# A change to a kernel

A Trainium2 kernel in Tile for eight cores. Each change is traced through the code before it is run; then its result is given, and at the end why.

## The inputs

From the reference program:

~~~python
kernel_name = 'mk_decoder_postln_d1_seqx_r4_31ab53'
~~~

The reference program's inputs, by name, type and shape, before any split over the cores:

~~~text
x: bfloat16 [4, 512, 512]
ctx_2048: bfloat16 [4, 512, 512]
L0_attn_ln_g: bfloat16 [512]
L0_attn_ln_b: bfloat16 [512]
L0_attn_Wq: bfloat16 [512, 512]
L0_attn_bq: bfloat16 [512]
L0_attn_Wk: bfloat16 [512, 512]
L0_attn_bk: bfloat16 [512]
L0_attn_Wv: bfloat16 [512, 512]
L0_attn_bv: bfloat16 [512]
L0_attn_Wo: bfloat16 [512, 512]
L0_attn_bo: bfloat16 [512]
L0_ffn_router_weight: bfloat16 [512, 64]
L0_ffn_gate_proj: bfloat16 [64, 512, 192]
L0_ffn_up_proj: bfloat16 [64, 512, 192]
L0_ffn_down_proj: bfloat16 [64, 192, 512]
~~~

## The kernel

This version passes the check below. Lines that stand in the diff are not repeated here, as marked.

~~~python
import numpy as np
import concourse.bass as bass
import concourse.tile as tile
from concourse import mybir
BF = mybir.dt.bfloat16
F16 = mybir.dt.float16
F32 = mybir.dt.float32
I32 = mybir.dt.int32
U32 = mybir.dt.uint32
ALU = mybir.AluOpType
AF = mybir.ActivationFunctionType
AX = mybir.AxisListType.X
GROUPS = [list(range(8))]
NEG = -1.0e9
SCALE = 1.0 / float(np.sqrt(32.0))
def input_shard_spec():
    b = ("core_a", "core_b")
    e = ("core_a", "core_b", "hbm")
    return {
        "x": (b, None, None),
        "ctx_2048": (b, None, None),
        "L0_ffn_gate_proj": (e, None, None),
        "L0_ffn_up_proj": (e, None, None),
        "L0_ffn_down_proj": (e, None, None),
    }
def _consts():
    p = np.arange(128)
    ident = np.eye(128)
    tri = np.where(p[None, :] <= p[:, None], 0.0, NEG)
    ustrict = (p[:, None] < p[None, :]) * 1.0
    ones = np.ones((128, 128))
    cb = np.concatenate([ident, tri, ustrict, ones], axis=1)
    iota16 = np.tile(np.arange(16.0), (128, 1))
    rowp1 = np.zeros((128, 16))
    for bb in range(4):
        for blk in range(4):
            a = 0 if blk < 2 else 1
            h = {0: 0, 1: 1, 2: 1, 3: 0}[blk]
            rowp1[:, bb * 4 + blk] = a * 1024 + (2 * bb + h) * 128 + p + 1
    rmat = ((p[:, None] % 16) % 8 == p[None, :] // 16) * 1.0
    emask = np.zeros((128, 8, 2))
    emask[p, p // 16, (p % 16) // 8] = 1.0
    lomask = (np.arange(16)[None, :] == (p % 16)[:, None]) * 1.0
    ch = np.concatenate([iota16, rowp1, rmat, emask.reshape(128, -1), lomask], axis=1)
    trash = (2049.0 + p)[:, None]
    return cb.astype(np.float32), ch.astype(np.float32), trash.astype(np.float32)
def kernel(tc, ins, outs):
# ... lines 48 to 66 stand in the diff
        wk = es.enter_context(tc.sbuf_pool(name="wk", bufs=2))
        es_at = contextlib.ExitStack()
# ... lines 69 to 160 stand in the diff
            tp = pa("tpx")
            for i in range(4):
# ... lines 163 to 169 stand in the diff
        cbp = po("cbp", [128, 12])
        for i, w_ in enumerate((wq, wkk, wv)):
            for m in range(4):
# ... lines 173 to 185 stand in the diff
                kp = pb("kp")
                cols = slice(128 * m, 128 * (m + 1))
                for k in range(4):
                    nc.tensor.matmul(kp[:, 0:512], wkk[:, k, cols], xh[:, k, :], start=(k == 0), stop=False)
                    nc.tensor.matmul(kp[:, 0:512], wkk[:, k, cols], xl[:, k, :], start=False, stop=(k == 3))
                for k in range(4):
# ... lines 192 to 208 stand in the diff
                nc.tensor.matmul(vp[:], xh[:, k, 128 * i:128 * (i + 1)], wv[:, k, :], start=(k == 0), stop=False)
                nc.tensor.matmul(vp[:], xl[:, k, 128 * i:128 * (i + 1)], wv[:, k, :], start=False, stop=(k == 3))
# ... lines 211 to 294 stand in the diff
            nc.vector.tensor_scalar(bvr[:, 1, m, :], bvr[:, 0, m, :], -1.0, bcol[:, 8 + m:9 + m], ALU.mult, ALU.add)
        cps = pa("cps")
        for m in range(4):
# ... lines 298 to 356 stand in the diff
                nc.tensor.transpose(tq[:, k, :], x2f[:, a, k::4], id32[:])
            nc.scalar.copy(x2T[:, :, 128 * a:128 * (a + 1)], tq[:])
        wt = W.tile([128, 2, 64], BF, name="wt")
        for a in range(2):
            lp = po("lp", [128, 64])
            for k in range(4):
                nc.tensor.matmul(lp[:], x2T[:, k, 128 * a:128 * (a + 1)], wr32[:, k, :], start=(k == 0), stop=(k == 3))
            lg = wk.tile([128, 64], F32, tag="lg", bufs=2, name="lg")
            nc.vector.tensor_copy(lg[:], lp[:])
            m8 = wk.tile([128, 8], F32, tag="m8", bufs=2, name="m8")
            nc.vector.max(m8[:], lg[:])
            nm = wk.tile([128, 1], F32, tag="nm", bufs=2, name="nm")
            nc.vector.tensor_scalar_mul(nm[:], m8[:, 0:1], -1.0)
            ex = wk.tile([128, 64], F32, tag="ex", bufs=2, name="ex")
            nc.scalar.activation(out=ex[:], in_=lg[:], func=AF.Exp, bias=nm[:, 0:1])
            nc.vector.tensor_scalar_max(ex[:], ex[:], 1e-30)
            sm = wk.tile([128, 1], F32, tag="sm", bufs=2, name="sm")
            em = wk.tile([128, 64], F32, tag="em", bufs=2, name="em")
            nc.vector.scalar_tensor_tensor(em[:], lg[:], m8[:, 7:8], ex[:], ALU.is_ge, ALU.mult, accum_out=sm[:])
            nc.vector.reciprocal(sm[:], sm[:])
            nc.vector.tensor_scalar_mul(wt[:, a, :], em[:], sm[:, 0:1])
        wall = W.tile([128, 8, 2, 64], BF, name="wall")
        with tc.collective(replica_groups=GROUPS, shared_outs=[wall[:], xg[:, :]], sems=3) as cc:
            i1 = cc.remote_dma_broadcast_einops(wall[:].rearrange("p r a e -> p r (a e)"), wt[:].rearrange("p a e -> p (a e)"),
                                                remote_sem=cc.sems[0], repeat="R p f -> S p R f")
            incs = []
            for a in range(2):
                incs.append(cc.remote_dma_broadcast_einops(xg[1024 * a:1024 * (a + 1), :], x2[:, a, :], remote_sem=cc.sems[1 + a],
                                                           repeat="R p d -> S (R p) d"))
            cc.wait_inc(cc.sems[0], i1, acquire=[wall[:]])
            for a in range(2):
                cc.wait_inc(cc.sems[1 + a], incs[a], acquire=[xg[1024 * a:1024 * (a + 1), :]])
        es_at.close()
        MO = es.enter_context(tc.sbuf_pool(name="mo", bufs=1, reuse_waits="tile"))
        pidv = nc.vector.partition_id()
        wl = W.tile([128, 16, 8], F16, name="wl")
        wv4 = wall[:].rearrange("p (b h) a e -> p b h a e", h=2)
        wlv = wl[:].rearrange("p (b k) e -> p b k e", k=4)
        for bk, (hh, a) in enumerate(((0, 0), (1, 0), (1, 1), (0, 1))):
            nc.vector.tensor_copy(wlv[:, :, bk, :], wv4[:, :, hh, a, bass.ds(pidv * 8, 8)])
        mk = W.tile([128, 16, 8], BF, name="mk")
        for bk, (hh, a) in enumerate(((0, 0), (1, 0), (1, 1), (0, 1))):
            nc.vector.tensor_scalar(mk[:].rearrange("p (b k) e -> p b k e", k=4)[:, :, bk, :], wv4[:, :, hh, a, bass.ds(pidv * 8, 8)], 0.0, None, ALU.is_gt)
        pp = pa("pos")
        nc.tensor.matmul(pp[:, 0:128], ustr, mk[:].rearrange("p c e -> p (c e)"), start=True, stop=False)
        for c in range(15):
            nc.tensor.matmul(pp[:, 8 * (c + 1):128].rearrange("p (c e) -> p c e", e=8), ones,
                             mk[:, c:c + 1, :].to_broadcast([128, 15 - c, 8]), start=False, stop=(c == 14))
        pm = W.tile([128, 128], F32, name="pm")
        nc.vector.scalar_tensor_tensor(pm[:], mk[:].rearrange("p c e -> p (c e)"), -4096.0, pp[:, 0:128], ALU.mult, ALU.add)
        pi = W.tile([128, 128], I32, name="pi")
        nc.vector.tensor_scalar_add(pi[:], pm[:], 4096.0)
        hi_i = W.tile([128, 128], I32, name="hi_i")
        nc.vector.tensor_single_scalar(hi_i[:], pi[:], 4, ALU.arith_shift_right)
        lo_i = W.tile([128, 128], I32, name="lo_i")
        nc.vector.tensor_single_scalar(lo_i[:], pi[:], 15, ALU.bitwise_and)
        hf = W.tile([128, 128], F16, name="hf")
        nc.vector.tensor_copy(hf[:], hi_i[:])
        lf = W.tile([128, 128], F16, name="lf")
        nc.vector.tensor_copy(lf[:], lo_i[:])
        H = MO.tile([128, 128, 16], F16, name="H")
        it = iota16.rearrange("p (o s) -> p o s", o=1).to_broadcast([128, 128, 16])
        nc.vector.tensor_tensor(H[:], hf[:].unsqueeze(2).to_broadcast([128, 128, 16]), it, ALU.is_equal)
        L = MO.tile([128, 128, 16], F16, name="L")
        nc.vector.tensor_tensor(L[:], lf[:].unsqueeze(2).to_broadcast([128, 128, 16]), it, ALU.is_equal)
        RW = MO.tile([128, 16, 2, 128], F16, name="RW")
        nc.vector.tensor_tensor(RW[:, :, 0, :], L[:].rearrange("p (c e) s -> p c (e s)", c=16), rowp1.unsqueeze(2).to_broadcast([128, 16, 128]), ALU.mult)
        for c in range(16):
            nc.vector.tensor_tensor(RW[:, c, 1, :].rearrange("p (e s) -> p e s", e=8), L[:, 8 * c:8 * c + 8, :],
                                    wl[:, c, :].unsqueeze(2).to_broadcast([128, 8, 16]), ALU.mult)
        D = pa("D")
        Hc = H[:].rearrange("p (c e) s -> p c (e s)", c=16)
        for c in range(16):
            nc.tensor.matmul(D[:, 0:256], Hc[:, c, :], RW[:, c, :, :].rearrange("p f s -> p (f s)"), start=(c == 0), stop=(c == 15))
        E2 = MO.tile([128, 2, 8, 2, 16], F16, name="E2")
        for f in range(2):
            nc.vector.tensor_tensor(E2[:, f], D[:, 128 * f:128 * f + 128].rearrange("p (e o s) -> p e o s", e=8, o=1).to_broadcast([128, 8, 2, 16]),
                                    emask.unsqueeze(3).to_broadcast([128, 8, 2, 16]), ALU.mult)
        S2 = pa("S2")
        nc.tensor.matmul(S2[:], rmat, E2[:].rearrange("p f e b s -> p (f e b s)"), start=True, stop=True)
        E3 = MO.tile([128, 32, 16], F32, name="E3")
        nc.vector.tensor_tensor(E3[:], S2[:].rearrange("p (x s) -> p x s", s=16), lomask.rearrange("p (o s) -> p o s", o=1).to_broadcast([128, 32, 16]), ALU.mult)
        S = W.tile([128, 32], F32, name="S")
        nc.vector.reduce_sum(S[:], E3[:], axis=AX)
        gidx = W.tile([128, 16], U32, name="gidx")
        nc.vector.tensor_scalar(gidx[:], S[:, 0:16], -1.0, 0.0, ALU.add, ALU.max)
        tz = W.tile([128, 16], F32, name="tz")
        nc.vector.tensor_scalar(tz[:], S[:, 0:16], 0.0, trash[:, 0:1], ALU.is_equal, ALU.mult)
        sidx = W.tile([128, 16], U32, name="sidx")
        nc.vector.scalar_tensor_tensor(sidx[:], S[:, 0:16], -1.0, tz[:], ALU.add, ALU.add)
        for q in range(4):
# ... lines 448 to 454 stand in the diff
                                                 in_offset=bass.IndirectOffsetOnAxis(ap=gidx[:, 2 * e + b:2 * e + b + 1], axis=0))
                    for k in range(4):
                        nc.tensor.transpose(tp[:, k, 128 * b:128 * (b + 1)], xs[:, k::4], ident)
                xeT = MO.tile([128, 4, 256], BF, tag="xeT", bufs=4, name="xeT")
                nc.vector.tensor_copy(xeT[:], tp[:])
                xeTs.append(xeT)
            gp = pb("gp")
            rp_ = pa("rp")
            for j in range(2):
                e = 2 * q + j
                for w_, off in ((gw, 0), (uw, 512)):
                    for k in range(4):
                        nc.tensor.matmul(gp[:, off + 256 * j:off + 256 * j + 256], w_[:, e, k, 0:128], xeTs[j][:, k, :], start=(k == 0), stop=(k == 3))
            for j in range(2):
                e = 2 * q + j
                for w_, off in ((gw, 0), (uw, 256)):
                    for k in range(4):
                        nc.tensor.matmul(rp_[64 * j:64 * j + 64, off:off + 256], w_[:, e, k, 128:192], xeTs[j][:, k, :], start=(k == 0), stop=(k == 3))
            s0 = MO.tile([128, 512], BF, tag="s0", bufs=2, name="s0")
            nc.scalar.activation(out=s0[:], in_=gp[:, 0:512], func=AF.Silu)
            h0 = MO.tile([128, 512], BF, tag="h0", bufs=2, name="h0")
            nc.vector.tensor_tensor(h0[:], s0[:], gp[:, 512:1024], ALU.mult)
            s1 = MO.tile([128, 256], BF, tag="s1", bufs=2, name="s1")
            nc.scalar.activation(out=s1[:], in_=rp_[:, 0:256], func=AF.Silu)
            h1 = MO.tile([128, 256], BF, tag="h1", bufs=2, name="h1")
            nc.vector.tensor_tensor(h1[:], s1[:], rp_[:, 256:512], ALU.mult)
            for j in range(2):
                e = 2 * q + j
                for b in range(2):
                    yp = po("yp2", [128, 512])
                    nc.tensor.matmul(yp[:], h0[:, 256 * j + 128 * b:256 * j + 128 * b + 128], d0[:, e, :], start=True, stop=False)
                    nc.tensor.matmul(yp[:], h1[64 * j:64 * j + 64, 128 * b:128 * b + 128], d1[64 * j:64 * j + 64, q, :], start=False, stop=True)
                    ys = MO.tile([128, 512], BF, tag="ys", bufs=6, name="ys")
                    nc.scalar.activation(out=ys[:], in_=yp[:], func=AF.Copy, scale=S[:, 16 + 2 * e + b:17 + 2 * e + b])
                    nc.gpsimd.indirect_dma_start(out=pg[:, :], out_offset=bass.IndirectOffsetOnAxis(ap=sidx[:, 2 * e + b:2 * e + b + 1], axis=0),
                                                 in_=ys[:], in_offset=None, compute_op=ALU.add)
        part = MO.tile([128, 2, 8, 512], BF, name="part")
        with tc.collective(replica_groups=GROUPS, shared_outs=[part[:]], sems=2) as cc:
            incs = []
            for a in range(2):
                incs.append(cc.remote_dma_broadcast_einops(part[:, a], pg[1024 * a:1024 * (a + 1), :], remote_sem=cc.sems[a],
                                                           rearrange="R (S p) d -> S p R d"))
            for a in range(2):
                cc.wait_inc(cc.sems[a], incs[a], acquire=[part[:, a]])
        xo = MO.tile([128, 2, 512], BF, name="xo")
        for a in range(2):
            yp = pa("yf")
            for r in range(8):
# ... lines 503 to 509 stand in the diff
            incs = []
            for a in range(2):
                incs.append(cc.remote_dma_broadcast_einops(fin[:, a], xo[:, a, :], remote_sem=cc.sems[a], repeat="R p d -> S p R d"))
            for a in range(2):
                cc.wait_inc(cc.sems[a], incs[a], acquire=[fin[:, a]])
        for a in range(2):
            fv = fin[:, a].rearrange("p (b h) d -> p b h d", h=2)
            for hh in range(2):
                bk = (hh if a == 0 else 3 - hh) * 128
                eng = nc.sync if hh == 0 else nc.scalar
                eng.dma_start(out=out[:, bk:bk + 128, :].rearrange("b t d -> t b d"), in_=fv[:, :, hh, :])
~~~

## The check

Each version is built for the chip and then run in the instruction-level simulator with its race detector on. The run must end, and the outputs must be finite and agree with the reference within bounds. A version can fail by a data race, a semaphore race, a deadlock, NaN or inf, wrong values, a read of memory that it has not written, or a refusal by the build. The simulator fills memory that was never written with NaN and refuses most reads of bytes that still belong to an earlier tile. Tile gives a tile its slot at its first write; tiles of one tag take their slots in the order in which the code first writes them, while other ready work may be reordered; a deadlock over slots is found when the kernel is built. The race detector takes semaphore waits and drains, with what follows from them, as order. Queue order serves between TensorE's matmuls and transposes, except in the row-tile case below; on another engine it does not order a compute instruction's write after an earlier compute instruction's read, whatever the distance. It also counts as data races, when nothing orders them, two engines on one PSUM bank and 32-partition quadrant, reads included; two matmuls from different row tiles of one tiling mode into one bank and quadrant; and two Pool instructions in which different Q7 cores both read or both write the same 16 partitions, the cores being counted from each operand's start partition. A wait on an engine's compute instruction covers its earlier compute instructions. Most reads of SBUF or PSUM bytes last written under another tensor's name are refused, padding included.

## Change 1, to the kernel above

~~~diff
--- before.py
+++ after.py
@@ -48,19 +48,18 @@
     nc = tc.nc
     out = outs[0]
     cb_np, ch_np, trash_np = _consts()
-    ksel = np.zeros((3, 16, 512), np.float32)
-    ksel[0] = 1.0
-    ksel[1, :, 128:256] = 1.0
-    ksel[2, :, 384:512] = 1.0
-    qsel = np.zeros((8, 2, 16, 256), np.float32)
+    aux = np.zeros((8, 3, 16, 768), np.float32)
+    aux[:, 0, :, 256:768] = 1.0
+    aux[:, 1, :, 384:512] = 1.0
+    aux[:, 2, :, 640:768] = 1.0
     for c in range(8):
-        qsel[c, 0, :, 0:128] = NEG if c % 2 == 0 else 0.0
-        qsel[c, 1, :, 128:256] = 0.0 if c % 2 == 0 else NEG
+        aux[c, 1, :, 0:128] = NEG if c % 2 == 0 else 0.0
+        aux[c, 2, :, 128:256] = 0.0 if c % 2 == 0 else NEG
+    import ml_dtypes
     cb_d = nc.inline_tensor(cb_np, name="cst_b")
     ch_d = nc.inline_tensor(ch_np, name="cst_h")
     tr_d = nc.inline_tensor(trash_np, name="cst_t")
-    ks_d = nc.inline_tensor(ksel, name="cst_k")
-    qs_d = nc.inline_tensor(qsel, name="cst_q")
+    ax_d = nc.inline_tensor(aux.astype(ml_dtypes.bfloat16), name="cst_a")
     import contextlib
     with contextlib.ExitStack() as es:
         W = es.enter_context(tc.sbuf_pool(name="w", bufs=1))
@@ -69,92 +68,82 @@
         AT = es_at.enter_context(tc.sbuf_pool(name="at", bufs=1))
         ps = es.enter_context(tc.psum_pool(name="ps", bufs=1))
         def pa(name, shape=(128, 512), dt=F32):
-            return ps.tile(list(shape), dt, tag="a", bufs=2, name=name)
+            return ps.tile(list(shape), dt, tag="a", bufs=3, name=name)
         def pb(name):
             return ps.tile([128, 1024], F32, tag="b", bufs=2, name=name)
         def po(name, shape, dt=F32):
             return ps.tile(list(shape), dt, tag="o", bufs=1, name=name)
-        def pt(name, shape, dt=BF):
-            return ps.tile(list(shape), dt, tag="t", bufs=1, name=name)
+        PE_ORDER = {mybir.EngineType.PE}
         pid = nc.sync.partition_id()
         h = pid % 2
         blk = [h * 128, (1 - h) * 128, (3 - h) * 128, (2 + h) * 128]
         xk = AT.tile([128, 4, 512], BF, name="xk")
         for i in range(4):
             nc.sync.dma_start(out=xk[:, i, :], in_=ins["x"][0, bass.ds(blk[i], 128), :])
+        id32 = W.tile([128, 128], F32, name="id32")
+        nc.scalar.dma_start(out=id32[:], in_=cb_d[:, 0:128])
+        gb = W.tile([128, 2, 4], BF, name="gb")
+        nc.scalar.dma_start(out=gb[:, 0, :], in_=ins["L0_attn_ln_g"][:].rearrange("(p k) -> p k", k=4))
+        nc.scalar.dma_start(out=gb[:, 1, :], in_=ins["L0_attn_ln_b"][:].rearrange("(p k) -> p k", k=4))
+        def wload(name, eng, pat="(p k) n -> p k n"):
+            t = AT.tile([128, 4, 512], BF, tag=name, name=name)
+            kw = {"k": 4} if "(p k)" in pat else {"m": 4}
+            eng.dma_start(out=t[:], in_=ins[name][:, :].rearrange(pat, **kw))
+            return t
         cb = W.tile([128, 512], BF, name="cb")
         nc.gpsimd.dma_start(out=cb[:], in_=cb_d[:, :])
         ident, tri, ustr, ones = (cb[:, 128 * i:128 * (i + 1)] for i in range(4))
-        id32 = W.tile([128, 128], F32, name="id32")
-        nc.scalar.dma_start(out=id32[:], in_=cb_d[:, 0:128])
-        def wload(name, eng, pat="(p k) n -> p k n"):
-            t = AT.tile([128, 4, 512], BF, name=name)
-            kw = {"k": 4} if "(p k)" in pat else {"m": 4}
-            eng.dma_start(out=t[:], in_=ins[name][:, :].rearrange(pat, **kw))
-            return t
-        gb = W.tile([128, 2, 4], BF, name="gb")
-        nc.scalar.dma_start(out=gb[:, 0, :], in_=ins["L0_attn_ln_g"][:].rearrange("(p k) -> p k", k=4))
-        nc.scalar.dma_start(out=gb[:, 1, :], in_=ins["L0_attn_ln_b"][:].rearrange("(p k) -> p k", k=4))
         wkk = wload("L0_attn_Wk", nc.scalar)
         wq = wload("L0_attn_Wq", nc.scalar)
         brow = AT.tile([12, 128], BF, name="brow")
         for i, n in enumerate(("bq", "bk", "bv")):
-            nc.scalar.dma_start(out=brow[4 * i:4 * i + 4, :], in_=ins["L0_attn_" + n][:].rearrange("(m p) -> m p", m=4))
+            nc.gpsimd.dma_start(out=brow[4 * i:4 * i + 4, :], in_=ins["L0_attn_" + n][:].rearrange("(m p) -> m p", m=4))
         wv = wload("L0_attn_Wv", nc.scalar)
-        kst = AT.tile([128, 16, 512], BF, name="kst")
-        qst = AT.tile([128, 16, 256], BF, name="qst")
-        kst2 = AT.tile([128, 16, 512], BF, name="kst2")
-        qst2 = AT.tile([128, 16, 256], BF, name="qst2")
-        for kt, qt, r0 in ((kst, qst, 96), (kst2, qst2, 64)):
-            nc.gpsimd.dma_start(out=kt[r0:r0 + 3, :, :], in_=ks_d[:, :, :])
-            nc.gpsimd.memset(qt[r0:r0 + 1, :, :], 0.0)
-            nc.gpsimd.dma_start(out=qt[r0 + 1:r0 + 3, :, :], in_=qs_d[bass.ds(nc.gpsimd.partition_id(), 1), :, :, :].rearrange("o r h q -> (o r) h q"))
+        st1 = AT.tile([128, 16, 768], BF, name="st1")
+        st2 = AT.tile([128, 16, 768], BF, name="st2")
         ctx = AT.tile([128, 4, 512], BF, name="ctx")
         for i in range(4):
             nc.sync.dma_start(out=ctx[:, i, :], in_=ins["ctx_2048"][0, bass.ds(blk[i], 128), :])
-        wo = wload("L0_attn_Wo", nc.sync, "(m p) n -> p m n")
+        for stx, r0 in ((st1, 96), (st2, 64)):
+            nc.sync.dma_start(out=stx[r0:r0 + 3, :, :], in_=ax_d[bass.ds(pid, 1), :, :, :].rearrange("o r h q -> (o r) h q"))
+        wo = wload("L0_attn_Wo", nc.scalar, "(m p) n -> p m n")
         borow = AT.tile([1, 512], BF, name="borow")
-        nc.sync.dma_start(out=borow[:], in_=ins["L0_attn_bo"][:].rearrange("(o n) -> o n", o=1))
+        nc.scalar.dma_start(out=borow[:], in_=ins["L0_attn_bo"][:].rearrange("(o n) -> o n", o=1))
         wr = W.tile([128, 4, 64], BF, name="wr")
-        nc.sync.dma_start(out=wr[:], in_=ins["L0_ffn_router_weight"][:, :].rearrange("(p k) n -> p k n", k=4))
-        ch = W.tile([128, 192], F16, name="ch")
-        nc.gpsimd.dma_start(out=ch[:], in_=ch_d[:, :])
-        iota16, rowp1, rmat = ch[:, 0:16], ch[:, 16:32], ch[:, 32:160]
-        emask = ch[:, 160:176].rearrange("p (e b) -> p e b", e=8)
-        lomask = ch[:, 176:192]
-        trash = W.tile([128, 1], F32, name="trash")
-        nc.sync.dma_start(out=trash[:], in_=tr_d[:, :])
+        nc.scalar.dma_start(out=wr[:], in_=ins["L0_ffn_router_weight"][:, :].rearrange("(p k) n -> p k n", k=4))
         half = W.tile([128, 4], F32, name="half")
-        nc.gpsimd.memset(half[:], -0.5)
+        nc.vector.memset(half[:], -0.5)
+        wu = AT.tile([128, 512], BF, name="wu")
+        nc.vector.memset(wu[:], 0.0)
         gbf = W.tile([128, 2, 4], F32, name="gbf")
         nc.vector.tensor_copy(gbf[:], gb[:])
         vh = AT.tile([128, 4, 16, 33], BF, name="vh")
-        nc.gpsimd.memset(vh[:, :, :, 32:33], 1.0)
         vl = AT.tile([128, 4, 16, 33], BF, name="vl")
-        nc.gpsimd.memset(vl[:, :, :, 32:33], 0.0)
         v2 = AT.tile([128, 4, 16, 33], BF, name="v2")
-        nc.gpsimd.memset(v2[:, :, :, 32:33], 1.0)
-        for i in range(4):
-            nc.gpsimd.tensor_copy(v2[:, i, :, 0:32], ctx[:, i, :].rearrange("p (h d) -> p h d", h=16))
         pg = nc.dram_tensor("pg", [2176, 512], BF)
         xg = nc.dram_tensor("xg", [2048, 512], BF)
-        z = AT.tile([128, 512], BF, name="z")
-        nc.gpsimd.memset(z[:], 0.0)
-        def ln_stats(y, name):
-            st = wk.tile([128, 6], F32, tag="st", bufs=4, name="st" + name)
-            nc.vector.bn_stats(st[:], y)
-            mv = wk.tile([128, 2], F32, tag="mv", bufs=8, name="mv" + name)
-            nc.vector.bn_aggr(mv[:], st[:])
-            rs = wk.tile([128, 1], F32, tag="rs", bufs=8, name="rs" + name)
+        def warm(n):
+            wp = pa("wp")
+            for _ in range(n):
+                nc.tensor.matmul(wp[:], wu[:, 0:128], wu[:], start=True, stop=True)
+        def ln_rs(mv):
+            rs = wk.tile([128, 1], F32, tag="rs", bufs=8, name="rs")
             nc.vector.tensor_scalar_add(rs[:], mv[:, 1:2], 1e-5)
             nc.gpsimd.tensor_tensor(rs[:], rs[:], half[:, 0:1], ALU.pow)
-            return mv, rs
+            return rs
+        def ln_stats(y):
+            st = wk.tile([128, 6], F32, tag="st", bufs=4, name="st")
+            nc.vector.bn_stats(st[:], y)
+            mv = wk.tile([128, 2], F32, tag="mv", bufs=8, name="mv")
+            nc.vector.bn_aggr(mv[:], st[:])
+            return mv, ln_rs(mv)
         def ln_apply(dst, y, mv, rs):
             nc.vector.tensor_scalar(dst, y, mv[:, 0:1], rs[:, 0:1], ALU.subtract, ALU.mult)
         xn = AT.tile([128, 4, 512], F32, tag="A", name="xn")
         for i in range(4):
-            mv, rs = ln_stats(xk[:, i, :], f"a{i}")
+            mv, rs = ln_stats(xk[:, i, :])
             ln_apply(xn[:, i, :], xk[:, i, :], mv, rs)
+        warm(10)
         xh = AT.tile([128, 4, 512], BF, tag="B", name="xh")
         xl = AT.tile([128, 4, 512], BF, tag="C", name="xl")
         for k in range(4):
@@ -163,7 +152,7 @@
                 nc.tensor.transpose(tp[:, 128 * i:128 * (i + 1)], xn[:, i, k::4], id32[:])
             nc.scalar.activation(out=xh[:, k, :], in_=tp[:], func=AF.Identity, scale=gbf[:, 0, k:k + 1])
             nc.vector.scalar_tensor_tensor(xl[:, k, :], tp[:], gbf[:, 0, k:k + 1], xh[:, k, :], ALU.mult, ALU.subtract)
-        bps = pt("bps", [128, 12])
+        bps = po("bps", [128, 12], BF)
         nc.tensor.transpose(bps[:], brow[:], ident[0:12, 0:12])
         bcol = W.tile([128, 12], F32, name="bcol")
         nc.vector.tensor_copy(bcol[:], bps[:])
@@ -173,13 +162,11 @@
                 for k in range(4):
                     nc.tensor.matmul(cbp[:, 4 * i + m:4 * i + m + 1], w_[:, k, 128 * m:128 * (m + 1)], gb[:, 1, k:k + 1], start=(k == 0), stop=(k == 3))
         nc.vector.tensor_tensor(bcol[:], bcol[:], cbp[:], ALU.add)
-        khd = AT.tile([128, 4, 512], BF, name="khd")
-        kld = AT.tile([128, 4, 512], BF, name="kld")
-        qhd = AT.tile([128, 4, 256], BF, name="qhd")
-        qld = AT.tile([128, 4, 256], BF, name="qld")
+        dn = [AT.tile([128, 4, 768], BF, tag=f"D{i}", name=f"dn{i}") for i in range(3)]
         def own(t, k):
             return t[:, k, :].rearrange("p (a o t) -> p a o t", a=2, o=2)[:, :, 0, :]
         last_stack = None
+        st1v = st1[:].rearrange("p (m r) t -> p m r t", r=4)
         for mp in range(2):
             ms = slice(2 * mp, 2 * mp + 2)
             for m in (2 * mp, 2 * mp + 1):
@@ -192,17 +179,27 @@
                     qo = kp[:, 512:768].rearrange("p (a t) -> p a t", a=2)
                     nc.tensor.matmul(qo, wq[:, k, cols], own(xh, k), start=(k == 0), stop=False)
                     nc.tensor.matmul(qo, wq[:, k, cols], own(xl, k), start=False, stop=(k == 3))
-                nc.scalar.activation(out=khd[:, m, :], in_=kp[:, 0:512], func=AF.Identity, bias=bcol[:, 4 + m:5 + m])
-                nc.vector.scalar_tensor_tensor(kld[:, m, :], kp[:, 0:512], bcol[:, 4 + m:5 + m], khd[:, m, :], ALU.add, ALU.subtract)
-                nc.scalar.activation(out=qhd[:, m, :], in_=kp[:, 512:768], func=AF.Identity, bias=bcol[:, m:m + 1])
-                nc.vector.scalar_tensor_tensor(qld[:, m, :], kp[:, 512:768], bcol[:, m:m + 1], qhd[:, m, :], ALU.add, ALU.subtract)
-            kv = kst[:].rearrange("p (m r) t -> p m r t", r=4)
-            qv = qst[:].rearrange("p (m r) t -> p m r t", r=4)
+                nc.scalar.activation(out=dn[0][:, m, 256:768], in_=kp[:, 0:512], func=AF.Identity, bias=bcol[:, 4 + m:5 + m])
+                nc.vector.scalar_tensor_tensor(dn[1][:, m, 256:768], kp[:, 0:512], bcol[:, 4 + m:5 + m], dn[0][:, m, 256:768], ALU.add, ALU.subtract)
+                nc.gpsimd.tensor_copy(dn[2][:, m, 256:768], dn[0][:, m, 256:768])
+                nc.scalar.activation(out=dn[0][:, m, 0:256], in_=kp[:, 512:768], func=AF.Identity, bias=bcol[:, m:m + 1])
+                nc.vector.scalar_tensor_tensor(dn[2][:, m, 0:256], kp[:, 512:768], bcol[:, m:m + 1], dn[0][:, m, 0:256], ALU.add, ALU.subtract)
+                nc.gpsimd.tensor_copy(dn[1][:, m, 0:256], dn[0][:, m, 0:256])
             for r in range(4):
-                rr = slice(32 * r, 32 * r + 32)
-                for row, ks_, qs_ in ((0, khd, qhd), (32, kld, qhd), (64, khd, qld)):
-                    nc.sync.dma_start(out=kv[row:row + 32, ms, r, :], in_=ks_[rr, ms, :])
-                    last_stack = nc.sync.dma_start(out=qv[row:row + 32, ms, r, :], in_=qs_[rr, ms, :])
+                for b3 in range(3):
+                    last_stack = nc.sync.dma_start(out=st1v[32 * b3:32 * b3 + 32, ms, r, :], in_=dn[b3][32 * r:32 * r + 32, ms, :])
+        cT = AT.tile([128, 4, 512], BF, name="cT")
+        for m in range(4):
+            tp = pa("tpc", [128, 512], BF)
+            for i in range(4):
+                nc.tensor.transpose(tp[:, 128 * i:128 * (i + 1)], ctx[:, i, 128 * m:128 * (m + 1)], ident)
+            nc.scalar.copy(cT[:, m, :], tp[:])
+        st2v = st2[:].rearrange("p (m r) t -> p m r t", r=4)
+        for r in range(4):
+            for row in (0, 32):
+                nc.gpsimd.dma_start(out=st2v[row:row + 32, :, r, 256:768], in_=cT[32 * r:32 * r + 32, :, :])
+        nc.gpsimd.memset(vh[:, :, :, 32:33], 1.0)
+        nc.gpsimd.memset(vl[:, :, :, 32:33], 0.0)
         for i in range(4):
             vp = pa("vp")
             for k in range(4):
@@ -211,84 +208,6 @@
             vp3 = vp[:].rearrange("p (h d) -> p h d", h=16)
             nc.scalar.copy(vh[:, i, :, 0:32], vp3)
             nc.vector.tensor_tensor(vl[:, i, :, 0:32], vp3, vh[:, i, :, 0:32], ALU.subtract)
-        gw = W.tile([128, 8, 4, 192], BF, name="gw")
-        uw = W.tile([128, 8, 4, 192], BF, name="uw")
-        d0 = W.tile([128, 8, 512], BF, name="d0")
-        d1 = W.tile([128, 4, 512], BF, name="d1")
-        with tc.issue_after(last_stack.ins):
-            for i in range(17):
-                nc.sync.dma_start(out=pg[128 * i:128 * (i + 1), :], in_=z[:])
-            for q in range(4):
-                e2 = slice(2 * q, 2 * q + 2)
-                nc.sync.dma_start(out=gw[:, e2], in_=ins["L0_ffn_gate_proj"][e2, :, :].rearrange("e (p k) n -> p e k n", k=4))
-                nc.sync.dma_start(out=uw[:, e2], in_=ins["L0_ffn_up_proj"][e2, :, :].rearrange("e (p k) n -> p e k n", k=4))
-                nc.sync.dma_start(out=d0[:, e2], in_=ins["L0_ffn_down_proj"][e2, 0:128, :].rearrange("e p n -> p e n"))
-                nc.sync.dma_start(out=d1[0:64, q, :], in_=ins["L0_ffn_down_proj"][2 * q, 128:192, :])
-                nc.sync.dma_start(out=d1[64:128, q, :], in_=ins["L0_ffn_down_proj"][2 * q + 1, 128:192, :])
-        def attention(kt, qt, r0, vs, ao):
-            K1, K2 = r0 + 3, r0 + 3
-            for m in range(4):
-                hs = [4 * m + i for i in range(4)]
-                nmx = wk.tile([128, 2, 4], BF, tag="nmx", bufs=3, name="nmx")
-                for i in range(2):
-                    xa = pa("s1")
-                    for j in range(2):
-                        hd = hs[2 * i + j]
-                        nc.tensor.matmul(xa[:, 256 * j:256 * j + 256], qt[0:K1, hd, 0:128], kt[0:K1, hd, 0:256], start=True, stop=True)
-                        nc.tensor.matmul(xa[:, 256 * j:256 * j + 128], ident, tri, start=False, stop=True, skip_group_check=True)
-                    nc.vector.reduce_max(nmx[:, 0, 2 * i:2 * i + 2], xa[:].rearrange("p (j k) -> p j k", j=2), axis=AX, negate=True)
-                    for j in range(2):
-                        hd = hs[2 * i + j]
-                        xb = pa("s1")
-                        nc.tensor.matmul(xb[:], qt[0:K1, hd, 128:256], kt[0:K1, hd, :], start=True, stop=True)
-                        nc.tensor.matmul(xb[:, 256:384], ident, tri, start=False, stop=True, skip_group_check=True)
-                        nc.vector.reduce_max(nmx[:, 1, 2 * i + j:2 * i + j + 1], xb[:], axis=AX, negate=True)
-                mt = pt("mt", [4, 256])
-                for a in range(2):
-                    nc.tensor.transpose(mt[:, 128 * a:128 * (a + 1)], nmx[:, a, :], ident)
-                mts = wk.tile([4, 256], BF, tag="mts", bufs=3, name="mts")
-                nc.vector.tensor_copy(mts[:], mt[:])
-                for i in range(4):
-                    nc.sync.dma_start(out=qt[r0:r0 + 1, hs[i], :], in_=mts[i:i + 1, :])
-                p01s = []
-                for i in range(2):
-                    t01 = pb("s2")
-                    for j in range(2):
-                        hd = hs[2 * i + j]
-                        for kb in range(2):
-                            nc.tensor.matmul(t01[:, 512 * j + 256 * kb:512 * j + 256 * kb + 256], kt[0:K2, hd, 128 * kb:128 * kb + 128], qt[0:K2, hd, :], start=True, stop=True)
-                            if kb == 0:
-                                nc.tensor.matmul(t01[:, 512 * j:512 * j + 128], tri, ident, start=False, stop=True, skip_group_check=True)
-                    p01 = AT.tile([128, 1024], F16, tag="pT", bufs=6, name="p01")
-                    nc.scalar.activation(out=p01[:], in_=t01[:], func=AF.Exp, scale=SCALE)
-                    p01s.append(p01)
-                t23 = pb("s2")
-                for i in range(4):
-                    for kb in (2, 3):
-                        c0 = 256 * i + 128 * (kb - 2)
-                        nc.tensor.matmul(t23[:, c0:c0 + 128], kt[0:K2, hs[i], 128 * kb:128 * kb + 128], qt[0:K2, hs[i], 128:256], start=True, stop=True)
-                        if kb == 2:
-                            nc.tensor.matmul(t23[:, c0:c0 + 128], tri, ident, start=False, stop=True, skip_group_check=True)
-                p23 = AT.tile([128, 1024], F16, tag="pT", bufs=6, name="p23")
-                nc.scalar.activation(out=p23[:], in_=t23[:], func=AF.Exp, scale=SCALE)
-                o = po("o", [128, 2, 4, 33])
-                for i in range(4):
-                    pp_, b0 = p01s[i // 2], 512 * (i % 2)
-                    lA = [(pp_, b0, 0), (pp_, b0 + 256, 1)]
-                    lB = [(pp_, b0 + 128, 0), (pp_, b0 + 384, 1), (p23, 256 * i, 2), (p23, 256 * i + 128, 3)]
-                    for a, lst in ((0, lA), (1, lB)):
-                        n, tot = 0, len(lst) * len(vs)
-                        for src, c0, kb in lst:
-                            for v_ in vs:
-                                nc.tensor.matmul(o[:, a, i, :], src[:, c0:c0 + 128], v_[:, kb, hs[i], :], start=(n == 0), stop=(n == tot - 1))
-                                n += 1
-                rc = wk.tile([128, 2, 4, 1], F32, tag="rc", bufs=2, name="rc")
-                nc.vector.reciprocal(rc[:], o[:, :, :, 32:33])
-                nc.vector.tensor_tensor(ao[:, :, 128 * m:128 * m + 128].rearrange("p a (i d) -> p a i d", i=4), o[:, :, :, 0:32],
-                                        rc[:].to_broadcast([128, 2, 4, 32]), ALU.mult)
-        aos = AT.tile([128, 4, 512], F32, tag="A", name="aos")
-        ao1, ao2 = aos[:, 0:2, :], aos[:, 2:4, :]
-        attention(kst, qst, 96, (vh, vl), ao1)
         bvr = AT.tile([128, 2, 4, 128], BF, name="bvr")
         for m in range(4):
             nc.vector.tensor_copy(bvr[:, 0, m, :], bcol[:, 8 + m:9 + m].to_broadcast([128, 128]))
@@ -298,59 +217,168 @@
             for f in range(2):
                 nc.tensor.matmul(cps[:], bvr[:, f, m, :], wo[:, m, :], start=(m == 0 and f == 0), stop=False)
         nc.tensor.matmul(cps[:], cb[0:1, 384:512], borow[:], start=False, stop=True)
-        xr = AT.tile([128, 2, 512], F32, name="xr")
+        xr = AT.tile([128, 2, 512], F32, tag="L0_attn_Wk", name="xr")
         for a in range(2):
             nc.vector.tensor_tensor(xr[:, a, :], cps[:], xk[:, 2 * a, :], ALU.add)
-        cT = AT.tile([128, 4, 512], BF, tag="B", name="cT")
+        nc.gpsimd.memset(v2[:, :, :, 32:33], 1.0)
+        for i in range(4):
+            nc.gpsimd.tensor_copy(v2[:, i, :, 0:32], ctx[:, i, :].rearrange("p (h d) -> p h d", h=16))
+        gw = W.tile([128, 8, 4, 192], BF, name="gw")
+        uw = W.tile([128, 8, 4, 192], BF, name="uw")
+        d0 = W.tile([128, 8, 512], BF, name="d0")
+        d1 = W.tile([128, 4, 512], BF, name="d1")
+        nc.gpsimd.dma_start(out=pg[:, :].rearrange("(a p) d -> p a d", p=128), in_=wu[:].unsqueeze(1).to_broadcast([128, 17, 512]))
+        for q in range(2):
+            e4 = slice(4 * q, 4 * q + 4)
+            nc.gpsimd.dma_start(out=gw[:, e4], in_=ins["L0_ffn_gate_proj"][e4, :, :].rearrange("e (p k) n -> p e k n", k=4))
+            nc.gpsimd.dma_start(out=uw[:, e4], in_=ins["L0_ffn_up_proj"][e4, :, :].rearrange("e (p k) n -> p e k n", k=4))
+        nc.gpsimd.dma_start(out=d0[:], in_=ins["L0_ffn_down_proj"][:, 0:128, :].rearrange("e p n -> p e n"))
+        for j in range(2):
+            nc.gpsimd.dma_start(out=d1[64 * j:64 * j + 64], in_=ins["L0_ffn_down_proj"][:, 128:192, :].rearrange("(q j) p n -> j p q n", j=2)[j])
+        ch = W.tile([128, 192], F16, name="ch")
+        nc.gpsimd.dma_start(out=ch[:], in_=ch_d[:, :])
+        iota16, rowp1, rmat = ch[:, 0:16], ch[:, 16:32], ch[:, 32:160]
+        emask = ch[:, 160:176].rearrange("p (e b) -> p e b", e=8)
+        lomask = ch[:, 176:192]
+        trash = W.tile([128, 1], F32, name="trash")
+        nc.gpsimd.dma_start(out=trash[:], in_=tr_d[:, :])
+        def attention(sx, r0, vs, post):
+            K = r0 + 3
+            qs = lambda hd, lo, hi: sx[0:K, hd, lo:hi]
+            ks = lambda hd, lo, hi: sx[0:K, hd, 256 + lo:256 + hi]
+            nm, P = {}, {}
+            def p1(m, t):
+                if t == 0:
+                    nm[m] = wk.tile([128, 2, 4], BF, tag="nmx", bufs=3, name="nmx")
+                i = t // 3
+                xa = pa("s1")
+                if t % 3 == 0:
+                    for j in range(2):
+                        hd = 4 * m + 2 * i + j
+                        nc.tensor.matmul(xa[:, 256 * j:256 * j + 256], qs(hd, 0, 128), ks(hd, 0, 256), start=True, stop=True)
+                        nc.tensor.matmul(xa[:, 256 * j:256 * j + 128], ident, tri, start=False, stop=True, skip_group_check=True)
+                    nc.vector.reduce_max(nm[m][:, 0, 2 * i:2 * i + 2], xa[:].rearrange("p (j k) -> p j k", j=2), axis=AX, negate=True)
+                else:
+                    j = t % 3 - 1
+                    hd = 4 * m + 2 * i + j
+                    nc.tensor.matmul(xa[:], qs(hd, 128, 256), ks(hd, 0, 512), start=True, stop=True)
+                    nc.tensor.matmul(xa[:, 256:384], ident, tri, start=False, stop=True, skip_group_check=True)
+                    nc.vector.reduce_max(nm[m][:, 1, 2 * i + j:2 * i + j + 1], xa[:], axis=AX, negate=True)
+            def row(m):
+                mt = ps.tile([4, 256], BF, tag="t", bufs=1, name="mt")
+                for a in range(2):
+                    nc.tensor.transpose(mt[:, 128 * a:128 * (a + 1)], nm[m][:, a, :], ident)
+                mts = wk.tile([4, 256], BF, tag="mts", bufs=3, name="mts")
+                nc.vector.tensor_copy(mts[:], mt[:])
+                nc.sync.dma_start(out=sx[r0:r0 + 1, 4 * m:4 * m + 4, 0:256], in_=mts[:])
+            def s2(m, t):
+                tt = pb("s2")
+                if t < 2:
+                    for j in range(2):
+                        hd = 4 * m + 2 * t + j
+                        for kb in range(2):
+                            c0 = 512 * j + 256 * kb
+                            nc.tensor.matmul(tt[:, c0:c0 + 256], ks(hd, 128 * kb, 128 * kb + 128), qs(hd, 0, 256), start=True, stop=True)
+                            if kb == 0:
+                                nc.tensor.matmul(tt[:, c0:c0 + 128], tri, ident, start=False, stop=True, skip_group_check=True)
+                else:
+                    for i in range(4):
+                        for kb in (2, 3):
+                            c0 = 256 * i + 128 * (kb - 2)
+                            nc.tensor.matmul(tt[:, c0:c0 + 128], ks(4 * m + i, 128 * kb, 128 * kb + 128), qs(4 * m + i, 128, 256), start=True, stop=True)
+                            if kb == 2:
+                                nc.tensor.matmul(tt[:, c0:c0 + 128], tri, ident, start=False, stop=True, skip_group_check=True)
+                P[m, t] = AT.tile([128, 1024], F16, tag="pT", bufs=5, name="pT")
+                nc.scalar.activation(out=P[m, t][:], in_=tt[:], func=AF.Exp, scale=SCALE)
+            def av(m):
+                o = po("o", [128, 2, 4, 33])
+                for i in range(4):
+                    pp_, b0, p23 = P[m, i // 2], 512 * (i % 2), P[m, 2]
+                    lA = [(pp_, b0, 0), (pp_, b0 + 256, 1)]
+                    lB = [(pp_, b0 + 128, 0), (pp_, b0 + 384, 1), (p23, 256 * i, 2), (p23, 256 * i + 128, 3)]
+                    for a, lst in ((0, lA), (1, lB)):
+                        n, tot = 0, len(lst) * len(vs)
+                        for src, c0, kb in lst:
+                            for v_ in vs:
+                                nc.tensor.matmul(o[:, a, i, :], src[:, c0:c0 + 128], v_[:, kb, 4 * m + i, :], start=(n == 0), stop=(n == tot - 1))
+                                n += 1
+                rc = wk.tile([128, 2, 4, 1], F32, tag="rc", bufs=2, name="rc")
+                nc.vector.reciprocal(rc[:], o[:, :, :, 32:33])
+                aof = wk.tile([128, 2, 128], F32, tag="aof", bufs=2, name="aof")
+                nc.vector.tensor_tensor(aof[:].rearrange("p a (i d) -> p a i d", i=4), o[:, :, :, 0:32], rc[:].to_broadcast([128, 2, 4, 32]), ALU.mult)
+                post(m, aof)
+            with tc.manual_schedule(engines=PE_ORDER):
+                for t in range(6):
+                    p1(0, t)
+                for t in range(6):
+                    p1(1, t)
+                    if t == 3:
+                        row(0)
+                for m in range(4):
+                    for t in range(3):
+                        if m + 2 < 4:
+                            p1(m + 2, 2 * t)
+                            p1(m + 2, 2 * t + 1)
+                        if t == 0 and m + 1 < 4:
+                            row(m + 1)
+                        s2(m, t)
+                        if t == 0 and m > 0:
+                            av(m - 1)
+                av(3)
+        aoT = AT.tile([128, 4, 2, 2, 128], BF, tag="B", name="aoT")
+        def post1(m, aof):
+            hl = wk.tile([128, 2, 2, 128], BF, tag="hl", bufs=2, name="hl")
+            nc.gpsimd.tensor_copy(hl[:, :, 0, :], aof[:])
+            nc.gpsimd.tensor_tensor(hl[:, :, 1, :], aof[:], hl[:, :, 0, :], ALU.subtract)
+            hls.append(hl)
+        hls = []
+        attention(st1, 96, (vh, vl), post1)
         for m in range(4):
-            tp = pa("tpc", [128, 512], BF)
-            for i in range(4):
-                nc.tensor.transpose(tp[:, 128 * i:128 * (i + 1)], ctx[:, i, 128 * m:128 * (m + 1)], ident)
-            nc.scalar.copy(cT[:, m, :], tp[:])
-        kv2 = kst2[:].rearrange("p (m r) t -> p m r t", r=4)
-        for r in range(4):
-            for row in (0, 32):
-                nc.sync.dma_start(out=kv2[row:row + 32, :, r, :], in_=cT[32 * r:32 * r + 32, :, :])
-        x1 = W.tile([128, 2, 512], F32, name="x1")
-        qhl2 = AT.tile([128, 2, 4, 256], BF, tag="C", name="qhl2")
-        qh2, ql2 = qhl2[:, 0], qhl2[:, 1]
+            tp = pa("tpo", [128, 2, 2, 128], BF)
+            for a in range(2):
+                for f in range(2):
+                    nc.tensor.transpose(tp[:, a, f, :], hls[m][:, a, f, :], ident)
+            nc.scalar.copy(aoT[:, m], tp[:])
+        x1 = AT.tile([128, 2, 512], F32, tag="L0_attn_Wq", name="x1")
         for a in range(2):
-            tp = pa("tpo", [128, 4, 128])
-            for m in range(4):
-                nc.tensor.transpose(tp[:, m, :], ao1[:, a, 128 * m:128 * (m + 1)], id32[:])
-            aoh = AT.tile([128, 4, 128], BF, tag="aoh", bufs=2, name="aoh")
-            aol = AT.tile([128, 4, 128], BF, tag="aol", bufs=2, name="aol")
-            nc.scalar.copy(aoh[:], tp[:])
-            nc.vector.tensor_tensor(aol[:], tp[:], aoh[:], ALU.subtract)
             yp = pb("yp")
             for m in range(4):
-                nc.tensor.matmul(yp[:, 0:512], aoh[:, m, :], wo[:, m, :], start=(m == 0), stop=False)
-                nc.tensor.matmul(yp[:, 0:512], aol[:, m, :], wo[:, m, :], start=False, stop=(m == 3))
+                for f in range(2):
+                    nc.tensor.matmul(yp[:, 0:512], aoT[:, m, a, f, :], wo[:, m, :], start=(m == 0 and f == 0), stop=(m == 3 and f == 1))
             y = wk.tile([128, 512], F32, tag="y", bufs=2, name="y")
             nc.vector.tensor_tensor(y[:], yp[:, 0:512], xr[:, a, :], ALU.add)
-            mv, rs = ln_stats(y[:], f"b{a}")
+            mv, rs = ln_stats(y[:])
             ln_apply(x1[:, a, :], y[:], mv, rs)
-            tq = pa("tpq", [128, 4, 128])
-            for m in range(4):
-                nc.tensor.transpose(tq[:, m, :], x1[:, a, 128 * m:128 * (m + 1)], id32[:])
-            ac = slice(128 * a, 128 * (a + 1))
-            nc.scalar.copy(qh2[:, :, ac], tq[:])
-            nc.vector.tensor_tensor(ql2[:, :, ac], tq[:], qh2[:, :, ac], ALU.subtract)
-        qv2 = qst2[:].rearrange("p (m r) t -> p m r t", r=4)
-        for r in range(4):
-            for row, src in ((0, qh2), (32, ql2)):
-                nc.sync.dma_start(out=qv2[row:row + 32, :, r, :], in_=src[32 * r:32 * r + 32, :, :])
-        attention(kst2, qst2, 64, (v2,), ao2)
+            x1hl = AT.tile([128, 16, 64], BF, tag="x1hl", bufs=2, name="x1hl")
+            x1v = x1[:, a, :].rearrange("p (h d) -> p h d", h=16)
+            nc.scalar.copy(x1hl[:, :, 0:32], x1v)
+            nc.vector.tensor_tensor(x1hl[:, :, 32:64], x1v, x1hl[:, :, 0:32], ALU.subtract)
+            for g in range(2):
+                tq = pa("tpq", [64, 8, 128], BF)
+                for i in range(8):
+                    nc.tensor.transpose(tq[:, i, :], x1hl[:, 8 * g + i, :], ident)
+                if g == 0:
+                    nc.scalar.copy(st2[0:64, 0:8, 128 * a:128 * a + 128], tq[:])
+                else:
+                    nc.vector.tensor_copy(st2[0:64, 8:16, 128 * a:128 * a + 128], tq[:])
+        y2 = AT.tile([128, 2, 512], F32, tag="L0_attn_Wv", name="y2")
+        ysts = wk.tile([128, 2, 4, 6], F32, name="ysts")
+        def post2(m, aof):
+            cols = slice(128 * m, 128 * m + 128)
+            nc.gpsimd.tensor_tensor(y2[:, :, cols], aof[:], x1[:, :, cols], ALU.add)
+            for a in range(2):
+                nc.vector.bn_stats(ysts[:, a, m, :], y2[:, a, cols])
+        attention(st2, 64, (v2,), post2)
         x2f = W.tile([128, 2, 512], F32, name="x2f")
         x2 = W.tile([128, 2, 512], BF, name="x2")
-        x2T = W.tile([128, 4, 256], F32, name="x2T")
+        x2T = AT.tile([128, 4, 256], F32, tag="C", name="x2T")
         wr32 = W.tile([128, 4, 64], F32, name="wr32")
         nc.gpsimd.tensor_copy(wr32[:], wr[:])
         for a in range(2):
-            y = wk.tile([128, 512], F32, tag="y", bufs=2, name="y")
-            nc.vector.tensor_tensor(y[:], ao2[:, a, :], x1[:, a, :], ALU.add)
-            mv, rs = ln_stats(y[:], f"c{a}")
-            ln_apply(x2f[:, a, :], y[:], mv, rs)
+            mv = wk.tile([128, 2], F32, tag="mv", bufs=8, name="mv")
+            nc.vector.bn_aggr(mv[:], ysts[:, a, :, :].rearrange("p m s -> p (m s)"))
+            rs = ln_rs(mv)
+            ln_apply(x2f[:, a, :], y2[:, a, :], mv, rs)
             nc.gpsimd.tensor_copy(x2[:, a, :], x2f[:, a, :])
             tq = pa("tpr", [128, 4, 128])
             for k in range(4):
@@ -448,7 +476,7 @@
             xeTs = []
             for j in range(2):
                 e = 2 * q + j
-                tp = pt("tpe", [128, 4, 256])
+                tp = pa("tpe", [128, 4, 256], BF)
                 for b in range(2):
                     xs = MO.tile([128, 512], BF, tag="xs", bufs=8, name="xs")
                     nc.gpsimd.indirect_dma_start(out=xs[:], out_offset=None, in_=xg[:, :],
@@ -503,7 +531,7 @@
                 nc.tensor.matmul(yp[:], ident, part[:, a, r, :], start=(r == 0), stop=(r == 7))
             y = wk.tile([128, 512], F32, tag="y", bufs=2, name="y")
             nc.vector.tensor_tensor(y[:], yp[:], x2f[:, a, :], ALU.add)
-            mv, rs = ln_stats(y[:], f"d{a}")
+            mv, rs = ln_stats(y[:])
             ln_apply(xo[:, a, :], y[:], mv, rs)
         fin = MO.tile([128, 2, 8, 512], BF, name="fin")
         with tc.collective(replica_groups=GROUPS, shared_outs=[fin[:]], sems=2) as cc:
~~~

### Trace

1. The hunks, in order.
 - Constants: `ksel` and `qsel` become one `aux` [8, 3, 16, 768], stored bf16 as `cst_a`.
 - Pools and loads: PSUM tag `a` goes from `bufs=2` to `bufs=3`; helper `pt` is removed and `PE_ORDER` added; `kst`/`qst` pairs become `st1`/`st2`; loads move between queues; `wu`, `warm`, `ln_rs` appear; `z` goes.
 - `bps` moves from tag `t` to tag `o`.
 - `khd`, `kld`, `qhd`, `qld` become `dn[0..2]`; `st1` is filled by DMA from `dn`; `cT` moves earlier.
 - Expert weights move to the gpsimd queue. `attention` is rewritten with `p1`, `row`, `s2`, `av` under `tc.manual_schedule`.
 - `post1`, `post2`, `aoT`, `x1hl`, `y2`, `ysts` replace the old middle section; `x1`, `xr`, `y2`, `x2T` reuse tags.
 - `tpe` moves from `t` to `a`; the last `ln_stats` loses its name argument.

2. Constants. Query columns of a head are 0:256 and key columns 256:768. Row 0 has zeros in 0:256 and ones in 256:768; row 1 has NEG or 0 in 0:128 and ones in keys 128:256 (columns 384:512); row 2 has NEG or 0 in 128:256 and ones in keys 384:512 (columns 640:768). These match the old `ksel` and `qsel` rows. The zero in row 0 replaces the removed `memset(qt[r0:r0+1])`, and `stx[r0:r0+3]` writes all three rows before any matmul over `sx[0:K]`. Values and coverage close here.

3. PSUM space. Is the sum of the tags still 8 banks? The pool is `ps`, `bufs=1`, with explicit tag counts. Before: tag `a`, 2 slots of [128, 512] F32 = 2048 bytes, 2 banks; tag `b`, 2 slots of [128, 1024] F32 = 4096 bytes, 4 banks; tag `o`, 1 bank (largest `yp2`, 2048 bytes); tag `t`, 1 bank (`tpe` [128, 4, 256] BF = 2048 bytes). The total was 8 banks, 16384 bytes, all that a partition has: the Trainium skill's PSUM page gives 8 banks of 2 KiB.

4. After: `tag="a", bufs=3` is 3 banks, 6144 bytes. `pb` still has `[128, 1024], F32, tag="b", bufs=2`, 4 banks, 8192 bytes. `po` is 1 bank, 2048 bytes. That is 8 banks, 16384 bytes. The edit removes `pt`, moves `bps` to `po` and `tpe` to `pa`, which looks like a retirement of tag `t`. Is it retired?

5. No. `row` holds `mt = ps.tile([4, 256], BF, tag="t", bufs=1, name="mt")`. Its data is 512 bytes per partition, but a PSUM slot is padded to one bank, so it costs 2048 bytes. The sum is 3 + 4 + 1 + 1 = 9 banks, 18432 bytes against 16384. Even unpadded it is 16384 + 512 = 16896 bytes, still over. Could another tag have shrunk to make room? Tag `o` holds `o` [128, 2, 4, 33] F32 = 1056 bytes and `yp2` at 2048 bytes, so it keeps its bank. Tag `b` is used at full width in `s2` (`tt`, columns up to 1024), so it keeps 4. `ps` is entered on `es` and spans the kernel, and `row` runs in both attention calls while `p1`, `s2` and `av` use the other three tags. No printed line releases a tag's slots in between. The overflow stands.

6. Remaining places, first `hls`. `post1` writes `hl` with `bufs=2`, yet four are kept and read after `attention`. Does `hl` for m=2 wait on something behind it? Its slot is freed by the m=0 transposes, which sit after `av(3)`. `av(3)` needs the `o` slot, freed by the `aof` multiply of m=2, and `aof` of m=2 needs the `aof` slot of m=0, already read by `post1(0)`. `aof` of m=3 needs that of m=1, likewise read. So `av(3)` does not depend on `hl` of m=2; the m=0 transposes run, then `hl` of m=2 is written, then its own transposes. No cycle.

7. `pT` with `bufs=5`. Tensor order is s2(0,0), s2(0,1), s2(0,2), s2(1,0), av(0), s2(1,1), s2(1,2). Four tiles are live at `av(0)`, the fifth is taken by s2(1,1), and s2(1,2) takes a slot that `av(0)` freed. In the middle, s2(2,0) comes with three tiles of m=1 live, before `av(1)`. At the end `av(3)` follows s2(3,2). This closes by the printed loop.

8. `nmx` with `bufs=3`. Live at m=0, t=0: nm[0] already consumed by `row(0)`, nm[1] and nm[2]. `row(1)` follows p1(2,0) and p1(2,1) and reads only nm[1], complete by then. nm[3] starts at m=1, after `row(1)`. Three slots are enough.

9. Row writes. `row` copies `mts` [4, 256] into `sx[r0:r0+1, 4m:4m+4, 0:256]`, 1024 elements on each side, one partition outermost. The order is p1 reads of those heads, then `row`, then s2; Tile records these accesses on one tile. p1 of later heads touches other head indices. Whether the builder accepts the differing dimension split is not stated, so the verdict does not rest on it.

10. Reused tags. `xr`, `x1` and `y2` are [128, 2, 512] F32 = 4096 bytes in tags whose weights are [128, 4, 512] BF = 4096 bytes. `wkk` is last read by the K projection, `wq` by the same loop, `wv` by the V projection, all written earlier than the new tile. `aoT` is [128, 4, 2, 2, 128] BF = 4096 bytes in tag `B` after `xh`; `x2T` is 4096 bytes in tag `C` after `xl`. Sizes agree.

11. Engines. `post1` and `post2` run gpsimd on `aof`, `x1`, `y2` and `hl`, all SBUF. `st2[0:64, ...]` is written from `tq` of 64 partitions by scalar and vector, rows 0:32 high and 32:64 low, facing `cT` in both key row groups. The PSUM transposes that the change adds or moves write bf16 into bf16 tiles from bf16 sources. No engine rule is broken.

12. Weighing. SBUF growth is not totalled here, and the dependency checks close. The one certain fault is PSUM: tag `t` survives in `row` while tag `a` has taken its bank, so nine banks are asked of eight. It needs no schedule and is met while the kernel is built, before any simulation. The forecast is a refusal by the build for lack of PSUM space.

Verdict before the run: the build refuses it (chance of passing: 4 in 100).

### Result

The version was refused by the build.

~~~text
ValueError: Not enough space for pool "ps" with 18 kb per partition, max_allocated=0 in MemoryType.PSUM. There was 8 banks left
Pool allocated at kernel.py:79
~~~

## Trying a fix

Steps 3 to 5 already found this fault. The message's 18 kb per partition for pool "ps" are their nine padded banks; its 8 banks left are all that PSUM has. The line `mt = ps.tile([4, 256], BF, tag="t", bufs=1, name="mt")` keeps the ninth, so it must use an existing tag.

~~~diff
--- before.py
+++ after.py
@@ -266,5 +266,5 @@
                     nc.vector.reduce_max(nm[m][:, 1, 2 * i + j:2 * i + j + 1], xa[:], axis=AX, negate=True)
             def row(m):
-                mt = ps.tile([4, 256], BF, tag="t", bufs=1, name="mt")
+                mt = pa("mt", [4, 256], BF)
                 for a in range(2):
                     nc.tensor.transpose(mt[:, 128 * a:128 * (a + 1)], nm[m][:, a, :], ident)
~~~

The pool now asks for 3 + 4 + 1 = 8 banks, exactly 16 kb, and tag `t` is gone. In tensor order each `mt` waits only for a slot whose earlier tile `reduce_max` or a copy releases, and its own copy to `mts` releases it, so no cycle appears. The risk is a fault that the refusal hid: SBUF space, the two `hl` slots, or a race in the rewritten attention. Those checks closed in the trace, which favours a pass. Chance of passing: 74 in 100.

The patched version passed the check.

The run confirms that eight banks suffice and that the build accepts the four-row DMA; the patched version was not run on a chip. The patch cures the fault for the check. It gives up the separate `mt` slot: `mt` now shares three `a` slots with the `s1` tiles. "Those checks closed in the trace" is not true of SBUF space, which step 12 left without a total. "so it must use an existing tag" is too strong: tag `a` back at `bufs=2` would also make eight banks, but take back a line of the change. Tag `o` is another place.

## Why change 1 failed

A PSUM pool has to fit the eight banks of 2 KiB that the Trainium skill's PSUM page gives, and each tag takes its slots in whole banks, however small the tile. The limit is also in the message, and its total agrees with the padding. In the earlier kernel tag `a` had `bufs=2`, so `t` was the eighth bank.

On a chip. The build refuses this version, so no program exists and nothing reaches a chip.

The trace in hindsight. The forecast of a refusal was right. Steps 3 to 5 decided it, and the unpadded sum in step 5, 16384 + 512 = 16896 bytes, is correct too. The refusal alone settled only the space. In step 9, "one partition outermost" holds for the destination alone: the source `mts` has four partitions. The patched version then passed with the `row` DMA that step 9 left open and with the `hl`, `pT` and `nmx` slots of steps 6 to 8 unchanged. It also passed with the SBUF total that step 12 left out.

To carry over. When a change gives a freed PSUM bank to another tag, search every tile call for the old tag, the inlined ones too, and add up the PSUM pools that are open together in whole 2 KiB banks against eight.
